# Padding of the routed expert rows: late per-expert pad writes replaced by an up-front fill of every region, with scatters gated on its progress

A Trainium2 kernel in raw Bass, reviewed for correctness before it was run.

## The reference

~~~python
import numpy as np
import jax
import jax.numpy as jnp
def _softmax(x, axis=-1):
    return jax.nn.softmax(x, axis=axis)
def _gelu(x):
    return jax.nn.gelu(x, approximate=True)
def _silu(x):
    return jax.nn.silu(x)
def _sigmoid(x):
    return jax.nn.sigmoid(x)
def _layernorm(x, axis=-1, eps=1e-05):
    m = jnp.mean(x, axis=axis, keepdims=True)
    v = jnp.var(x, axis=axis, keepdims=True)
    return (x - m) / jnp.sqrt(v + eps)
def _scatter_add(tgt, idx, src, axis=0):
    return tgt.at[idx].add(src)
def _segment_sum(src, seg, n):
    return jax.ops.segment_sum(src, seg, n)
kernel_name = 'mk_adaln_d1_jaxref_r8_9ac680'
def setup_inputs(seed: int=0):
    np.random.seed(seed)
    _w = jnp.asarray
    def _L0_attn_setup():
        import jax, jax.numpy as jnp
        import numpy as np
        B, S, D = (1, 512, 128)
        H, W = (16, 64)
        HD = D // H
        key = jax.random.key(seed)
        k1, k2, k3 = jax.random.split(key, 3)
        x = jax.random.normal(k1, (B, S, D), dtype=jnp.float32)
        w_qkv = jax.random.normal(k2, (D, 3 * D), dtype=jnp.float32) * 0.02
        w_out = jax.random.normal(k3, (D, D), dtype=jnp.float32) * 0.02
        return {'x': x, 'w_qkv': w_qkv, 'w_out': w_out}
    _L0_attn_in = _L0_attn_setup()
    def _L0_ffn_setup():
        import jax, jax.numpy as jnp
        import numpy as np
        DIM = 128
        HID = 352
        E = 8
        TOPK = 2
        B, S = (4, 128)
        key = jax.random.key(seed)
        k_x, k_g, k1, k2, k3 = jax.random.split(key, 5)
        scale_d = 1.0 / np.sqrt(DIM)
        scale_h = 1.0 / np.sqrt(HID)
        return {'x': jax.random.normal(k_x, (B, S, DIM), dtype=jnp.float32), 'Wg': jax.random.normal(k_g, (E, DIM), dtype=jnp.float32) * scale_d, 'W1': jax.random.normal(k1, (E, HID, DIM), dtype=jnp.float32) * scale_d, 'W3': jax.random.normal(k3, (E, HID, DIM), dtype=jnp.float32) * scale_d, 'W2': jax.random.normal(k2, (E, DIM, HID), dtype=jnp.float32) * scale_h}
    _L0_ffn_in = _L0_ffn_setup()
    _L0_c = _w((lambda *s: np.random.randn(*s).astype(np.float32) * 0.05)(8, 128))
    _L0_wmod = _w((lambda *s: np.random.randn(*s).astype(np.float32) * 0.05)(128, 6 * 128) * 128 ** (-0.5))
    _d = {'L0_attn_x': _L0_attn_in['x'], 'L0_attn_w_qkv': _L0_attn_in['w_qkv'], 'L0_attn_w_out': _L0_attn_in['w_out'], 'L0_ffn_Wg': _L0_ffn_in['Wg'], 'L0_ffn_W1': _L0_ffn_in['W1'], 'L0_ffn_W3': _L0_ffn_in['W3'], 'L0_ffn_W2': _L0_ffn_in['W2'], 'L0_c': _L0_c, 'L0_wmod': _L0_wmod}
    _x0 = _d['L0_attn_x']
    _d['L0_attn_x'] = jax.random.normal(jax.random.fold_in(jax.random.key(seed), 1), (8, 256, 128), dtype=_x0.dtype)
    del _x0
    return _d
def reference(L0_attn_x, L0_attn_w_qkv, L0_attn_w_out, L0_ffn_Wg, L0_ffn_W1, L0_ffn_W3, L0_ffn_W2, L0_c, L0_wmod):
    def _L0_attn_ref(x, w_qkv, w_out):
        import jax, jax.numpy as jnp
        import numpy as np
        B, S, D = (1, 512, 128)
        H, W = (16, 64)
        HD = D // H
        b, s, d = x.shape
        qkv = x @ w_qkv
        q, k, v = jnp.split(qkv, 3, axis=-1)
        to_heads = lambda t: t.reshape(b, s, H, HD).transpose(0, 2, 1, 3)
        q, k, v = map(to_heads, (q, k, v))
        C = s // W
        qc = q.reshape(b, H, C, W, HD)
        kc = k.reshape(b, H, C, W, HD)
        vc = v.reshape(b, H, C, W, HD)
        zero = jnp.zeros_like(kc[:, :, :1])
        k_prev = jnp.concatenate([zero, kc[:, :, :-1]], axis=2)
        v_prev = jnp.concatenate([jnp.zeros_like(vc[:, :, :1]), vc[:, :, :-1]], axis=2)
        kcat = jnp.concatenate([k_prev, kc], axis=3)
        vcat = jnp.concatenate([v_prev, vc], axis=3)
        scores = jnp.einsum('bhcqd,bhckd->bhcqk', qc, kcat) / HD ** 0.5
        wq = jnp.arange(W)
        jk = jnp.arange(2 * W)
        ci = jnp.arange(C)
        causal = wq[:, None] + W >= jk[None, :]
        valid = ci[:, None, None] * W + jk[None, None, :] - W >= 0
        mask = causal[None] & valid
        scores = jnp.where(mask[None, None], scores, -jnp.inf)
        attn = jax.nn.softmax(scores, axis=-1)
        out = jnp.einsum('bhcqk,bhckd->bhcqd', attn, vcat)
        out = out.reshape(b, H, s, HD).transpose(0, 2, 1, 3).reshape(b, s, d)
        return out @ w_out
    def _L0_ffn_ref(x, Wg, W1, W3, W2):
        import jax, jax.numpy as jnp
        import numpy as np
        DIM = 128
        HID = 352
        E = 8
        TOPK = 2
        B, S = (4, 128)
        Bsz, Ssz, D = x.shape
        xt = x.reshape(Bsz * Ssz, D)
        scores = xt @ Wg.T
        top_vals, top_idx = jax.lax.top_k(scores, TOPK)
        weights = jax.nn.softmax(top_vals, axis=-1)
        h1 = jnp.einsum('td,ehd->teh', xt, W1)
        h3 = jnp.einsum('td,ehd->teh', xt, W3)
        expert_out = jnp.einsum('teh,edh->ted', jax.nn.silu(h1) * h3, W2)
        idx = top_idx[:, :, None]
        sel = jnp.take_along_axis(expert_out, idx, axis=1)
        out = jnp.sum(sel * weights[:, :, None], axis=1)
        return out.reshape(Bsz, Ssz, D)
    x = L0_attn_x
    mod = (_silu(L0_c) @ L0_wmod).reshape(L0_c.shape[0], 6, 1, -1)
    sa, ca, ga, sb, cb, gb = (mod[:, 0], mod[:, 1], mod[:, 2], mod[:, 3], mod[:, 4], mod[:, 5])
    ga = (2 * (ga >= 0) - 1) * jnp.maximum(jnp.abs(ga), 0.25)
    gb = (2 * (gb >= 0) - 1) * jnp.maximum(jnp.abs(gb), 0.25)
    h = _layernorm(x, axis=-1) * (1 + ca) + sa
    x = x + ga * _L0_attn_ref(h, L0_attn_w_qkv, L0_attn_w_out)
    h = _layernorm(x, axis=-1) * (1 + cb) + sb
    x = x + gb * _L0_ffn_ref(h, L0_ffn_Wg, L0_ffn_W1, L0_ffn_W3, L0_ffn_W2)
    return x
_drawn_inputs = setup_inputs
def setup_inputs(seed=0):
    import zlib
    import numpy as np
    out = dict(_drawn_inputs(seed))
    spreads = {}
    factors = {'L0_attn_w_qkv': 8.0, 'L0_attn_w_out': 8.0}
    for name, (base, spread) in spreads.items():
        noise = np.random.default_rng([zlib.crc32(name.encode()), seed]).standard_normal(out[name].shape)
        drawn = base * np.exp(spread * noise) if base else spread * noise
        out[name] = jnp.asarray(drawn.astype(out[name].dtype))
    for name, factor in factors.items():
        out[name] = (out[name] * factor).astype(out[name].dtype)
    return out
~~~

## The kernel before

This version passed the check below.

Parts that the change does not touch are left out, as marked.

~~~python
from contextlib import ExitStack
import concourse.bass as bass
from concourse import mybir
F32 = mybir.dt.float32
BF16 = mybir.dt.bfloat16
I32 = mybir.dt.int32
U32 = mybir.dt.uint32
ALU = mybir.AluOpType
ACT = mybir.ActivationFunctionType
AX_X = mybir.AxisListType.X
P = 128
B, S, D = 8, 256, 128
H, W = 16, 64
HD = D // H
E, TOPK, HID = 8, 2, 352
EPS = 1e-5
NT = B * S // P
TOKENS = B * S
REGION = TOKENS + P
N_ROWS = E * REGION + P
N_SLOTS = -(-(TOPK * TOKENS // P + E - 1) // 4) * 4
COUNTED = B - 3
N_EARLY = (COUNTED * TOPK * S - E * (P - 1)) // P
N_LATE = N_SLOTS - N_EARLY
PARTS = B
PART = NT // PARTS
POOL_PARTS = (0, 2, 4, 6)
PAY = D + 1
HIDP = 384
KT = HIDP // P
WE = 2 * HID + KT * D
LANE = 40
WIN = W + S
OUT_OF_RANGE = 1.0e6
MASKED = -1.0e30
G = 2 * B
RCOLS = 72
CF = {}
CR = {}
CB = {}
def _columns(table, names):
    at = 0
    for name, n in names:
        table[name] = (at, at + n)
        at += n
    return at
N_CF = _columns(CF, [("ident", P), ("headmask", H), ("iota8", E), ("base8", E), ("tokid", 2 * NT),
                     ("padrow", PAY), ("half", NT)])
N_CR = _columns(CR, [("steps", E * NT), ("tri8", E * E), ("slot", N_LATE * E), ("region", E), ("fours", N_LATE // 4)])
N_CB = _columns(CB, [("ident", P), ("before", P), ("ones", P), ("region", E), ("late", 4 * W), ("none", 4 * W)])
CB_USED = CB["late"][0]
def build(nc, x, c_t, wqkv, wout, wmod, wg_t, we, cf, cr, cb, out):
    routed = nc.dram_tensor("routed", [N_ROWS, PAY], F32, kind="Internal").ap()
    ranked = nc.dram_tensor("ranked", [TOPK * TOKENS, D], F32, kind="Internal").ap()
    mod_rows = nc.dram_tensor("mod_rows", [B, 4 * D], F32, kind="Internal").ap()
    with ExitStack() as ctx:
        def sb(name, shape, dt=F32):
            return ctx.enter_context(nc.sbuf_tensor(name, shape, dt))
        def sem(name):
            return ctx.enter_context(nc.semaphore(name))
        pairs = [ctx.enter_context(nc.psum_tensor(f"pair{i}", [P, 1024], F32)) for i in range(4)]
        bank = [pairs[i // 2][:, (i % 2) * 512:(i % 2) * 512 + 512] for i in range(8)]
        X, Y, Z = pairs[0], pairs[1], pairs[2]
        Z0, Z1, M0, M1 = bank[4], bank[5], bank[6], bank[7]
        S_BANKS = (bank[0], bank[1], bank[2], bank[3])
        F_BANKS = (bank[0], bank[1], bank[4], bank[5])
        XT_BANK, H1_BANK, H3_BANK = bank[0], bank[1:3], bank[3:5]
        GT_BANK, Y_BANK = (bank[5], bank[7]), bank[6]
# ... lines 69 to 111 left out
        centred = sb("centred", [P, 2, D])
        pay = [sb(f"pay{i}", [P, 2, TOPK, PAY]) for i in range(2)]
        h2_t = sb("h2_t", [P, 2, P])
        sc8 = sb("sc8", [P, 2, E])
# ... lines 116 to 120 left out
        hot_2 = sb("hot_2", [P, E], BF16)
        hot_sum = sb("hot_sum", [P, E], BF16)
        junk = sb("junk", [P, 2, TOPK, E])
        row_u = [sb(f"row_u{i}", [P, 2 * TOPK], U32) for i in range(2)]
        ends = sb("ends", [1, E])
        n_e = sb("n_e", [1, E])
        cmp_e = sb("cmp_e", [1, E, NT])
        tiles_e = sb("tiles_e", [1, E])
        cum_m = sb("cum_m", [1, E, E])
        cum_e = sb("cum_e", [1, E])
        taken = sb("taken", [1, 1 + E])
        used = sb("used", [1, E + 1])
        jump = sb("jump", [1, E])
        hop = sb("hop", [1, E])
        ge = sb("ge", [1, N_LATE, E])
        ge_t = sb("ge_t", [1, N_LATE, E])
        slot_e = sb("slot_e", [1, N_LATE])
        slot_t = sb("slot_t", [1, N_LATE])
        fours = sb("fours", [1, 1])
        begun = sb("begun", [1, N_LATE // 4])
        table = sb("table", [1, 2 * N_SLOTS + E + 1], I32)
        xt_in = [sb(f"xt_in{i}", [P, PAY]) for i in range(4)]
        ix_u = [sb(f"ix_u{i}", [P, 1], U32) for i in range(4)]
        x_t = [sb(f"x_t{i}", [P, P]) for i in range(2)]
        act1 = [sb(f"act1_{i}", [P, HID]) for i in range(2)]
        gated = [sb(f"gated{i}", [P, HIDP]) for i in range(2)]
        gated_t = [sb(f"gated_t{i}", [P, HIDP]) for i in range(2)]
        y_sb = [sb(f"y_sb{i}", [P, D]) for i in range(4)]
        fin_y = sb("fin_y", [P, NT, TOPK, D])
        fin_b = sb("fin_b", [P, NT, D])
        ex = sb("ex", [P, NT])
        exd = sb("exd", [P, NT])
        w_hi = sb("w_hi", [P, NT])
        w_lo = sb("w_lo", [P, NT])
        def cf_(name, rows=P):
            a, z = CF[name]
            return cf_sb[0:rows, a:z]
        def cr_(name):
            a, z = CR[name]
            return cr_sb[:, a:z]
        def cb_(name):
            a, z = CB[name]
            return cb_sb[:, a:z]
        ident, ident_b, headmask = cf_("ident"), cb_("ident"), cf_("headmask")
        ones_b = cb_("ones")
        nd_high = nd[:, :, :, :].rearrange("p s j i -> p (s j i)").bitcast(BF16).rearrange(
            "p (s j i h) -> p s j i h", s=4, j=4, h=2)
        def group(t, j):
            return t[32 * j:32 * j + 32]
        def mod(b, which):
            return mod_bc[:, (b * 4 + which) * D:(b * 4 + which + 1) * D]
        def x_tile(t):
            return x_all[:, t, :]
        ld_c = sem("ld_c")
        ld_x0 = sem("ld_x0")
# ... lines 176 to 231 left out
        pay_ready = sem("pay_ready")
        h2t_done = sem("h2t_done")
        h2t_copied = sem("h2t_copied")
        gate_done = sem("gate_done")
        sc8_ready = sem("sc8_ready")
        top8_ready = sem("top8_ready")
        ix8_ready = sem("ix8_ready")
        hot1_ready = sem("hot1_ready")
        hot_ready = sem("hot_ready")
        hot2_ready = sem("hot2_ready")
        prefix_done = sem("prefix_done")
        junk_ready = sem("junk_ready")
        rows_ready = sem("rows_ready")
        scattered = [sem(f"scattered{i}") for i in range(2)]
        dve_link = sem("dve_link")
        count_done = sem("count_done")
        count_read = sem("count_read")
        table_ready = sem("table_ready")
        fours_counted = sem("fours_counted")
        fours_ready = sem("fours_ready")
        padded = [sem(f"padded{i}") for i in range(2)]
        xt_loaded = [sem(f"xt_loaded{i}") for i in range(4)]
        xt_done = sem("xt_done")
        xt_copied = sem("xt_copied")
        ix_ready = sem("ix_ready")
        h1_done = sem("h1_done")
        h3_done = sem("h3_done")
        act1_ready = sem("act1_ready")
        gated_ready = sem("gated_ready")
        gt_done = sem("gt_done")
        gt_copied = sem("gt_copied")
        ye_done = sem("ye_done")
        ye_copied = sem("ye_copied")
        y_out = [sem(f"y_out{i}") for i in range(4)]
        fin_in = [sem(f"fin_in{i}") for i in range(PARTS)]
        ex_ready = sem("ex_ready")
        w_ready = sem("w_ready")
        weighted = sem("weighted")
        summed = sem("summed")
        gated_part = [sem(f"gated_part{i}") for i in range(PARTS)]
        part_done = [sem(f"part_done{i}") for i in range(PARTS)]
        fin_out = sem("fin_out")
        block = ctx.enter_context(nc.Block())
        def counter(eng, name):
            r = eng.alloc_register(f"{name}_count")
            eng.reg_mov(r, 0)
            return r
        def finish_part(eng, i):
            part = slice(PART * i, PART * i + PART)
            gb = mod(i, 3).unsqueeze(1).to_broadcast([P, PART, D])
            eng.tensor_tensor(fin_b[:, part, :], fin_b[:, part, :], gb, ALU.mult).then_inc(gated_part[i], 1)
            eng.wait_ge(gated_part[i], 1)
            eng.tensor_tensor(fin_b[:, part, :], fin_b[:, part, :], x_all[:, part, :], ALU.add).then_inc(part_done[i], 1)
        def late_fours(eng):
            eng.wait_ge(fours_ready, 1)
            return eng.value_load(table[0:1, 2 * N_SLOTS + E:2 * N_SLOTS + E + 1],
                                  min_val=(TOPK * TOKENS // P - N_EARLY) // 4, max_val=N_LATE // 4)
        WARM = (8, 5)
        def pad(eng, e, done):
            row = eng.value_load(table[0:1, 2 * N_SLOTS + e:2 * N_SLOTS + e + 1], min_val=0, max_val=N_ROWS - P)
            eng.dma_start(routed[bass.ds(row, P), :], cf_("padrow")).then_inc(done, 16)
        ACT_PADS = (5, 6, 7)
        STAGES = (("x", 2), ("h", 1), ("t", 0), ("y", -1))
        LOOPED = N_EARLY - 3
        STRAIGHT = LOOPED + 4
        def over_slots(eng, step, aside=None):
            aside = aside or (lambda i, at: None)
            for s in range(-2, STRAIGHT):
                if s == STRAIGHT - 1:
                    n = late_fours(eng)
                step(s, s % 4, [c for c, d in STAGES if s + d >= 0], lambda at: aside(s + 2, at))
            with eng.Fori(1, n) as k:
                for r in range(4):
                    step(k * 4 + (LOOPED + r), (LOOPED + r) % 4, [c for c, _ in STAGES], lambda at: None)
            for r in range(4):
                step(n * 4 + (LOOPED + r), (LOOPED + r) % 4, [c for c, d in STAGES if d < 3 - r], lambda at: None)
        def after(s, n):
            return not isinstance(s, int) or s >= n
        @block.sync
        def _(sp):
            xv = x.rearrange("b (a p) d -> p (b a) d", p=P)
            sp.dma_start(x_all[:, 0:2, :], xv[:, 0:2, :]).then_inc(ld_x0, 16)
            sp.dma_start(ct_sb[:, :], c_t).then_inc(ld_c, 16)
            sp.dma_start(wmod_sb[:, 0:2 * D], wmod[:, 0:2 * D]).then_inc(ld_c, 16)
            sp.dma_start(cf_sb[:, :], cf).then_inc(ld_x0, 16)
            sp.dma_start(wqkv_sb[:, :], wqkv).then_inc(ld_w, 16)
            sp.dma_start(wmod_sb[:, 2 * D:6 * D], wmod[:, 2 * D:6 * D]).then_inc(ld_m, 16)
            sp.dma_start(cb_sb[:, :], cb[:, 0:CB_USED]).then_inc(ld_b, 16)
            la = CB["late"][0]
            for j in range(4):
                sp.dma_start(late32[32 * j:32 * j + 32, 0:W], cb[0:32, la:la + W]).then_inc(ld_b, 16)
                sp.dma_start(late32[32 * j:32 * j + 32, W:W + 32], cb[32:64, la + 32:la + W]).then_inc(ld_b, 16)
            sp.dma_start(x_all[:, 2:NT, :], xv[:, 2:NT, :]).then_inc(ld_x, 16)
            wv = wout.rearrange("(j r e) n -> r j e n", j=4, r=2)
            for r in range(2):
                sp.dma_start(wout_sb[64 * r:64 * r + 64, :], wv[r]).then_inc(ld_o, 16)
            sp.dma_start(wg_sb[:, :], wg_t).then_inc(ld_o, 16)
            sp.dma_start(cr_sb[:, :], cr).then_inc(ld_o, 16)
            sp.wait_ge(mod_done, 1)
            sp.dma_start(mod_rows, mod_s[:, :]).then_inc(mod_out, 16)
            sp.wait_ge(mod_out, 16)
            sp.dma_start(mod_bc[:, :], mod_rows.rearrange("b n -> (b n)").partition_broadcast(P)).then_inc(mod_in, 16)
            sp.dma_start(we_sb[:, :], we).then_inc(ld_e, 16)
            def load(s, r):
                if after(s, 4):
                    sp.wait_ge(xt_done, s - 3)
                    sp.wait_ge(ix_ready, s - 3)
                row = sp.value_load(table[0:1, bass.ds(s, 1)], min_val=0, max_val=N_ROWS - P)
                sp.dma_start(xt_in[r][:, :], routed[bass.ds(row, P), :]).then_inc(xt_loaded[r], 16)
            sp.wait_ge(table_ready, 1)
            for r in range(2):
                sp.wait_ge(scattered[r], 16 + 64 * ((COUNTED + 1 - r) // 2))
            for s in range(N_EARLY):
                load(s, s % 4)
            sp.wait_ge(table_ready, 2)
            sp_pads = [e for e in range(E) if e not in ACT_PADS]
            for e in sp_pads:
                pad(sp, e, padded[0])
            sp.wait_ge(padded[0], 16 * len(sp_pads))
            sp.wait_ge(padded[1], 16 * len(ACT_PADS))
            for r in scattered:
                sp.wait_ge(r, 16 + 64 * (B // 2))
            n_fours = late_fours(sp)
            with sp.Fori(N_EARLY // 4, n_fours + N_EARLY // 4) as k:
                for r in range(4):
                    load(k * 4 + r, r)
            for r in range(4):
                sp.wait_ge(y_out[r], n_fours * 16 + 4 * N_EARLY)
            rv = ranked.rearrange("(t p k) d -> p t (k d)", k=TOPK, p=P)
            for i in range(PARTS):
                part = slice(PART * i, PART * (i + 1))
                sp.dma_start(fin_y[:, part, :, :].rearrange("p t k d -> p t (k d)"),
                             rv[:, part, :]).then_inc(fin_in[i], 16)
            ov = out.rearrange("b (a p) d -> p (b a) d", p=P)
            for i in range(PARTS):
                part = slice(PART * i, PART * (i + 1))
                sp.wait_ge(part_done[i], 1)
                sp.dma_start(ov[:, part, :], fin_b[:, part, :]).then_inc(fin_out, 16)
            sp.wait_ge(fin_out, 16 * PARTS)
        @block.tensor
        def _(pe):
            mm = pe.matmul
            def warm_up(n):
# ... lines 375 to 389 left out
            def scores(g):
# ... lines 391 to 394 left out
                if g >= 1:
                    pe.wait_ge(max_y, g)
                late = late32[:, 0:W].unsqueeze(1).to_broadcast([P, 4, W])
                later = late32[:, W:W + 32].unsqueeze(1).to_broadcast([P, 4, 32])
                for a in range(2):
                    for j in range(4):
# ... lines 401 to 425 left out
            def scores_t(g):
# ... lines 427 to 447 left out
                for j in range(4):
                    one = group(ident_b, j)[:, 32 * j:32 * j + 32].unsqueeze(1).to_broadcast([32, 8, 32])
                    fv = F_BANKS[j].rearrange("p (s q) -> p s q", s=8)
                    mm(fv[64:128, :, 0:32], group(late32, j)[:, 0:W], one, start=False, stop=False,
                       skip_group_check=True)
                for j in range(4):
                    one = group(ident_b, j)[:, 32 * j:32 * j + 32].unsqueeze(1).to_broadcast([32, 8, 32])
                    fv = F_BANKS[j].rearrange("p (s q) -> p s q", s=8)
                    last = mm(fv[96:128, :, 32:64], group(late32, j)[:, W:W + 32], one, start=False, stop=True,
# ... lines 457 to 500 left out
            GATE_AT, PREFIX_AT = 4 * RCOLS, 2 * P
# ... lines 502 to 519 left out
            def period0(b):
# ... lines 521 to 544 left out
                if b < B:
                    if b + 1 < B:
                        pe.wait_ge(v_copied, b + 2)
                    else:
                        pe.wait_ge(count_read, 1)
                    neg_max_t(2 * b + 1)
# ... lines 551 to 597 left out
            pe.wait_ge(ld_e, 16)
            pe.wait_ge(table_ready, 1)
            w_at = [pe.alloc_register(f"w_at{q}") for q in range(4)]
            def weights(q, at, n):
                w = pe.snap(w_at[q], min_val=0, max_val=(E - 1) * WE)
                return we_sb[:, bass.ds(w + at, n)]
            def step(s, r, stages, aside):
                if "h" in stages:
# ... lines 606 to 611 left out
                if "x" in stages:
                    q = (r + 2) % 4
                    if isinstance(s, int) and s + 2 == N_EARLY:
                        pe.wait_ge(table_ready, 2)
                    pe.reg_load(w_at[q], table[0:1, bass.ds(s + (2 + N_SLOTS), 1)])
                    pe.wait_ge(xt_loaded[q], (s + 2 - q) * 4 + 16)
                    aside("before x")
# ... lines 619 to 676 left out
        def _(act):
# ... lines 678 to 686 left out
            def copy_qk(b):
# ... lines 688 to 693 left out
                act.activation(q_sb[:, :], M0[:, 0:S], ACT.Copy, scale=float(HD) ** -0.5).then_inc(q_copied, 1)
                act.copy(k_to[:, 0:W], M0[:, S:S + 1].to_broadcast([P, W]))
                act.copy(k_to[:, W:WIN], M0[:, S:2 * S]).then_inc(k_copied, 1)
            def copy_v(b):
# ... lines 698 to 700 left out
            def exp_to(g, half):
                src, done = (X, exp_x) if half == 0 else (Z, exp_z)
                act.wait_ge(f_done, g + 1)
                act.activation(pt[:, 2 * half:2 * half + 2, :].rearrange("p j k -> p (j k)"), src[:, :],
                               ACT.Exp).then_inc(done, 1)
            def copy_neg_max(g):
                act.wait_ge(t_done, g + 1)
# ... lines 708 to 768 left out
                    act.wait_ge(xt_done, s + 3)
                    if after(s, 0):
                        act.wait_ge(h3_done, s + 1)
                    act.copy(x_t[r % 2][:, :], XT_BANK[:, 0:P]).then_inc(xt_copied, 1)
                if "y" in stages:
                    q = (r - 1) % 4
                    act.wait_ge(ye_done, s)
                    if after(s, 5):
                        act.wait_ge(y_out[q], (s - 1 - q) * 4)
                    act.copy(y_sb[q][:, :], Y_BANK[:, 0:D]).then_inc(ye_copied, 1)
                aside("a")
            def aside(i, at):
                if i == 0:
                    copy_pay(B - 2)
                if i == 1:
                    copy_on_t(B - 1, XT_BANK)
                if i == 4:
                    copy_pay(B - 1)
                if i == 5:
                    copy_h2t(B - 1, XT_BANK)
                if i == 11:
                    act.wait_ge(table_ready, 2)
                    for e in ACT_PADS:
                        pad(act, e, padded[1])
            over_slots(act, step, aside)
            act.wait_ge(ex_ready, 1)
            act.activation(ex[:, :], exd[:, :], ACT.Exp).then_inc(ex_ready, 1)
            act.wait_ge(w_ready, 1)
            for i in range(PARTS):
                act.wait_ge(fin_in[i], 16)
                for t in range(PART * i, PART * (i + 1)):
                    last = act.activation(fin_b[:, t, :], fin_y[:, t, 1, :], ACT.Copy, scale=w_lo[:, t:t + 1])
                last.then_inc(weighted, 1)
        @block.vector
        def _(dve):
            links = [0]
            def link(ins):
                links[0] += 1
                ins.then_inc(dve_link, 1)
                dve.wait_ge(dve_link, links[0])
            dve.memset(idle[:, :], 0.0).then_inc(idle_ready, 1)
            dve.memset(h_t[:, 0:W], 0.0)
            dve.memset(nd[:, :, :, :].rearrange("p s j i -> p (s j i)"), 0.0)
            for i in range(2):
# ... lines 813 to 832 left out
            def neg_max(g):
                dve.wait_ge(s_done, g + 1)
                if g >= 1:
                    dve.wait_ge(t_done, g)
                for half, (src, done) in enumerate(((X, max_x), (Y, max_y))):
                    dve.tensor_reduce(nd[:, :, 2 * half:2 * half + 2, 0].rearrange("p s j -> p j s"),
                                      src[:, :].rearrange("p (j s k) -> p j s k", j=2, s=4), AX_X, ALU.max,
                                      negate=True).then_inc(done, 1)
                dve.wait_ge(max_y, g + 1)
                dve.tensor_tensor(nd[:, :, :, 1], nd[:, :, :, 0], nd_high[:, :, :, 0, 1],
# ... lines 843 to 846 left out
            def divide_output(e):
# ... lines 848 to 851 left out
                dve.tensor_tensor(o_n[:, :, :].rearrange("p a (r g d) -> p (a r) g d", r=2, g=8),
                                  rv[:, :, 0:64].rearrange("p x (g d) -> p x g d", g=8),
                                  rden[:, :, :].unsqueeze(3).to_broadcast([P, 4, 8, HD]),
                                  ALU.mult).then_inc(on_ready, 1)
            def add_residual(e, m):
# ... lines 857 to 877 left out
            def modulate_2(e):
                par = e % 2
                dve.wait_ge(scattered[par], (e // 2) * 64 + 16)
                dve.tensor_copy(pay[par][:, :, :, D],
                                cf_("tokid")[:, e * 4:e * 4 + 4].rearrange("p (a k) -> p a k", a=2))
                dve.wait_ge(rstd2_ready, e + 1)
                dve.wait_ge(centred_ready, e + 1)
# ... lines 885 to 889 left out
            GATE_AT, PREFIX_AT = 4 * RCOLS, 2 * P
            def choose_experts(e, m):
# ... lines 892 to 903 left out
                dve.wait_ge(ix8_ready, e + 1)
                dve.tensor_tensor(hot[:, :, :, :], ix8[:, :, 0:TOPK].unsqueeze(3).to_broadcast([P, 2, TOPK, E]),
                                  cf_("iota8").unsqueeze(1).unsqueeze(1).to_broadcast([P, 2, TOPK, E]),
                                  ALU.is_equal).then_inc(hot1_ready, 1)
                dve.wait_ge(hot1_ready, e + 1)
                dve.tensor_tensor(hot_b[:, :, :], hot[:, :, 0, :], hot[:, :, 1, :], ALU.add).then_inc(hot_ready, 1)
                dve.wait_ge(hot_ready, e + 1)
                dve.tensor_tensor(hot_2[:, :], hot_b[:, 0, :], hot_b[:, 1, :], ALU.add).then_inc(hot2_ready, 1)
            def place_rows(e, m):
                dve.wait_ge(prefix_done, e + 1)
                dve.tensor_tensor(junk[:, :, :, :], hot[:, :, :, :],
                                  m[:, PREFIX_AT:PREFIX_AT + 2 * E].rearrange("p (a e) -> p a e", a=2).unsqueeze(2)
                                  .to_broadcast([P, 2, TOPK, E]), ALU.mult).then_inc(junk_ready, 1)
            def choose_rows(e):
                dve.wait_ge(hot2_ready, e + 1)
                dve.tensor_tensor(hot_sum[:, :], hot_sum[:, :], hot_2[:, :], ALU.add)
                dve.wait_ge(junk_ready, e + 1)
                with nc.allow_low_precision(reason="one term of a sum is not zero, and whole"):
                    dve.tensor_reduce(row_u[e % 2][:, :], junk[:, :, :, :].rearrange("p a k e -> p (a k) e"), AX_X,
                                      ALU.add).then_inc(rows_ready, 1)
            def read_counts(m, n):
                dve.wait_ge(count_done, n)
                dve.tensor_copy(ends[:, :], m[0:1, 0:E]).then_inc(count_read, 1)
            def table_tiles(early):
                dve.wait_ge(count_read, 1 if early else 2)
                link(dve.scalar_tensor_tensor(out=n_e[:, :], in0=ends[:, :], scalar=float(P - 1) if early else 0.0,
                                              in1=cf_("base8", 1), op0=ALU.subtract, op1=ALU.subtract))
                if not early:
                    dve.tensor_copy(table[:, 2 * N_SLOTS:2 * N_SLOTS + E], ends[:, :])
                link(dve.tensor_tensor(cmp_e[:, :, :], n_e[:, :].unsqueeze(2).to_broadcast([1, E, NT]),
                                       cr_("steps").rearrange("p (e j) -> p e j", e=E), ALU.is_gt))
                link(dve.tensor_reduce(tiles_e[:, :], cmp_e[:, :, :], AX_X, ALU.add))
                if not early:
                    link(dve.tensor_tensor(tiles_e[:, :], tiles_e[:, :], used[:, 0:E], ALU.subtract))
            def table_sums(early):
                link(dve.tensor_tensor(cum_m[:, :, :], cr_("tri8").rearrange("p (e f) -> p e f", e=E),
                                       tiles_e[:, :].unsqueeze(1).to_broadcast([1, E, E]), ALU.mult))
                dve.tensor_tensor(jump[:, :], cr_("region") if early else hop[:, :], tiles_e[:, :], ALU.subtract)
                link(dve.tensor_reduce(cum_e[:, :], cum_m[:, :, :], AX_X, ALU.add))
            def table_passed(n):
                slots = cr_("slot").rearrange("p (s e) -> p s e", e=E)[:, 0:n, :]
                link(dve.tensor_tensor(ge[:, 0:n, :], slots, cum_e[:, :].unsqueeze(1).to_broadcast([1, n, E]), ALU.is_ge))
                dve.tensor_reduce(slot_e[:, 0:n], ge[:, 0:n, :], AX_X, ALU.add)
                link(dve.tensor_tensor(ge_t[:, 0:n, :], ge[:, 0:n, :], jump[:, :].unsqueeze(1).to_broadcast([1, n, E]),
                                       ALU.mult))
            def table_rows(n, first):
                link(dve.tensor_reduce(slot_t[:, 0:n], ge_t[:, 0:n, :], AX_X, ALU.add))
                dve.tensor_scalar(slot_e[:, 0:n], slot_e[:, 0:n], float(E - 1), None, ALU.min)
                slots = cr_("slot").rearrange("p (s e) -> p s e", e=E)[:, 0:n, 0]
                link(dve.scalar_tensor_tensor(out=slot_t[:, 0:n], in0=slot_t[:, 0:n], scalar=used[:, 0:1], in1=slots,
                                              op0=ALU.add, op1=ALU.add))
                dve.tensor_scalar(table[:, N_SLOTS + first:N_SLOTS + first + n], slot_e[:, 0:n], float(WE), None, ALU.mult)
                dve.tensor_scalar(table[:, first:first + n], slot_t[:, 0:n], float(E * REGION // P), float(P),
                                  ALU.min, ALU.mult).then_inc(table_ready, 1)
            def table_used():
                link(dve.tensor_scalar(taken[:, 1:], cum_e[:, :], float(N_EARLY), None, ALU.min))
# ... lines 960 to 982 left out
            dve.wait_ge(q_copied, 1)
            dve.tensor_tensor(qm[0][:, 2:4, :], q_sb[:, :].unsqueeze(1).to_broadcast([P, 2, S]),
                              quadmask[:, 2:4].unsqueeze(2).to_broadcast([P, 2, S]), ALU.mult).then_inc(qm_dve, 1)
            dve.wait_ge(ld_x, 16)
            norm_stats(2, 2)
# ... lines 988 to 995 left out
            def period0(b):
# ... lines 997 to 1008 left out
                if b + 2 < B:
                    norm(b + 2, 3 if b < 2 else 4 if b < 4 else 5)
            def period1(b):
                if b + 1 < B:
# ... lines 1013 to 1045 left out
            def aside(i, at):
# ... lines 1047 to 1063 left out
                if i == 7 and at == "a":
                    choose_experts(B - 1, XT_BANK)
                if i == 9:
                    if at == "a":
                        read_counts(XT_BANK, 2)
                        place_rows(B - 1, XT_BANK)
                    if at == "b":
                        choose_rows(B - 1)
                        table_tiles(False)
                    if at == "c":
                        table_sums(False)
                if i == 10:
                    if at == "a":
                        table_passed(N_LATE)
                    if at == "c":
                        table_rows(N_LATE, N_EARLY)
                        link(dve.tensor_scalar(begun[:, :], cr_("fours"), cum_e[:, E - 1:E], None, ALU.is_lt))
                        dve.tensor_reduce(fours[:, :], begun[:, :], AX_X, ALU.add).then_inc(fours_counted, 1)
                if i == 11 and at == "c":
                    dve.wait_ge(fours_counted, 1)
                    dve.tensor_copy(table[:, 2 * N_SLOTS + E:], fours[:, :]).then_inc(fours_ready, 1)
                    difference()
            def step(s, r, stages, aside):
                aside("a")
                if "h" in stages:
                    n = (r + 1) % 2
                    dve.wait_ge(h3_done, s + 2)
                    dve.wait_ge(act1_ready, s + 2)
                    if after(s, 1):
                        dve.wait_ge(gt_done, s)
                    dve.tensor_tensor(gated[n][:, 0:HID], H3_BANK[n][:, 0:HID], act1[n][:, :],
                                      ALU.mult).then_inc(gated_ready, 1)
                aside("b")
                if "h" in stages:
                    q = (r + 1) % 4
                    dve.wait_ge(xt_loaded[q], (s + 1 - q) * 4 + 16)
                    if after(s, 3):
                        dve.wait_ge(y_out[q], (s + 1 - q) * 4)
                    dve.tensor_copy(ix_u[q][:, :], xt_in[q][:, D:D + 1]).then_inc(ix_ready, 1)
                if "t" in stages:
                    dve.wait_ge(gt_done, s + 1)
# ... lines 1105 to 1110 left out
            for i in range(PARTS):
# ... lines 1112 to 1115 left out
                last.then_inc(summed, 1)
                if i not in POOL_PARTS:
                    dve.wait_ge(summed, i + 1)
                    finish_part(dve, i)
        @block.gpsimd
        def _(pool):
# ... lines 1122 to 1129 left out
                pool.memset(v[0:W, 0:H, 3 * HD:4 * HD], 0.0).then_inc(lanes_zeroed, 1)
            pool.wait_ge(lanes_zeroed, 6)
            def inv_std(count, t, n):
                pool.wait_ge(var_ready, count)
                pool.tensor_tensor(rstd[:, t:t + n], veps[:, t:t + n], cf_("half")[:, 0:n], ALU.pow).then_inc(rstd_ready, 1)
            def inv_std2(e):
                pool.wait_ge(var2_ready, e + 1)
                pool.tensor_tensor(rstd2[:, :], veps2[:, :], cf_("half")[:, 0:2], ALU.pow).then_inc(rstd2_ready, 1)
            def gate_wout(b):
                if b >= 1:
                    pool.wait_ge(y_done, b)
                pool.tensor_tensor(wout_g[:, :], wout_sb[:, :], mod(b, 0), ALU.mult).then_inc(woutg_ready, 1)
            def mask_q(b, quads):
                pool.wait_ge(q_copied, b + 1)
                if b >= 2:
                    pool.wait_ge(f_done, 2 * b - 2)
                pool.tensor_tensor(qm[b % 2][:, 0:quads, :], q_sb[:, :].unsqueeze(1).to_broadcast([P, quads, S]),
                                   quadmask[:, 0:quads].unsqueeze(2).to_broadcast([P, quads, S]),
                                   ALU.mult).then_inc(qm_pool, 1)
            def rows_chosen(e):
                pool.wait_ge(rows_ready, e + 1)
                pool.wait_ge(pay_ready, e + 1)
            def scatter_tile(e, p):
                for k in range(TOPK):
                    at = bass.IndirectOffsetOnAxis(ap=row_u[e % 2][:, 2 * p + k:2 * p + k + 1], axis=0)
                    pool.indirect_dma_start(routed[:, :], at, pay[e % 2][:, p, k, :], None).then_inc(scattered[e % 2], 16)
            def scatter(e):
                rows_chosen(e)
                for p in range(2):
                    scatter_tile(e, p)
            pool.wait_ge(ld_x0, 32)
            inv_std(1, 0, 2)
            block4 = ident.rearrange("p (j k d) -> p j k d", j=4, k=4)
            pool.tensor_copy(perm_o[:, 0:64].rearrange("p (j k d) -> p j k d", j=4, k=2), block4[:, :, 0:2, :])
            pool.tensor_copy(perm_o[:, 64:RCOLS].rearrange("p (j k) -> p j k", j=4),
                             block4[:, :, 2:4, 0]).then_inc(perm_ready, 1)
            pool.wait_ge(quad_ready, 1)
            mask_q(0, 2)
            inv_std(2, 2, 2)
            pool.wait_ge(ld_o, 64)
            for p in range(2):
                pool.dma_start(routed[E * REGION + p * W:E * REGION + (p + 1) * W, :],
                               cf_("padrow", W)).then_inc(scattered[p], 16)
            inv_std(3, 4, 4)
            for b in range(B):
# ... lines 1175 to 1187 left out
            def store(s, q):
# ... lines 1189 to 1191 left out
                pool.wait_ge(ix_ready, slots)
                pool.indirect_dma_start(ranked[:, :], bass.IndirectOffsetOnAxis(ap=ix_u[q][:, 0:1], axis=0),
                                        y_sb[q][:, :], None, bounds_check=TOPK * TOKENS - 1,
                                        oob_is_err=False).then_inc(y_out[q], 16)
# ... lines 1196 to 1214 left out
def constants():
    import numpy as np
    f = np.zeros((P, N_CF), np.float32)
    put = lambda name, a: f.__setitem__((slice(None), slice(*CF[name])), np.broadcast_to(a, (P, CF[name][1] - CF[name][0])))
    row = np.arange(P)[:, None]
    put("ident", np.eye(P))
    put("headmask", row // HD == np.arange(H))
    put("iota8", np.arange(E))
    put("base8", np.arange(E) * REGION)
    put("tokid", (np.arange(2 * NT) // 2 * P + row) * TOPK + np.arange(2 * NT) % 2)
    put("padrow", np.where(np.arange(PAY) == D, OUT_OF_RANGE, 0.0))
    put("half", -0.5)
    v = np.zeros((1, N_CR), np.float32)
    put = lambda name, a: v.__setitem__((slice(None), slice(*CR[name])), a)
    put("steps", np.tile(np.arange(NT) * P, E))
    put("tri8", (np.arange(E) <= np.arange(E)[:, None]).ravel())
    put("slot", np.repeat(np.arange(N_LATE), E))
    put("fours", np.arange(N_LATE // 4) * 4)
    put("region", np.where(np.arange(E) < E - 1, REGION // P, 2 * E * REGION // P))
    g = np.zeros((P, N_CB), np.float32)
    put = lambda name, a: g.__setitem__((slice(None), slice(*CB[name])), np.reshape(a, (P, -1)))
    put("ident", np.eye(P))
    put("before", row < np.arange(P))
    put("region", np.tile(np.arange(E) * (REGION // P), (P, 1)))
    put("ones", np.ones((P, P)))
    late = np.where(np.arange(W) > row % W, MASKED, 0.0)
    put("late", np.repeat(late[:, None], 4, 1))
    put("none", np.full((P, 4 * W), MASKED))
    return f, v, g.astype(mybir.dt.np(BF16))
def kernel(L0_attn_x, L0_attn_w_qkv, L0_attn_w_out, L0_ffn_Wg, L0_ffn_W1, L0_ffn_W3, L0_ffn_W2, L0_c, L0_wmod):
    import numpy as np
# ... lines 1246 to 1259 left out
    args = {k: nc.dram_tensor(k, w.shape, mybir.dt.from_np(w.dtype), kind="ExternalInput").ap()
            for k, w in arrays.items()}
    out = nc.dram_tensor("out", [B, S, D], F32, kind="ExternalOutput").ap()
    build(nc, out=out, **args)
    r = run_bass_kernel_spmd(nc, [arrays], core_ids=[0])
    return r.results[0]["out"]
~~~

## The change

The change takes the pad writes off the late path, where they had to wait for the final expert counts. The sync engine now fills all eight expert regions of `routed` with `padrow` early, in 17 DMAs that each cover 128 rows of every region. The scatter of batch e waits only for the first 2(e+1) fills, batch 7's for all 17, because a batch of 256 tokens adds at most 256 rows to an expert. The per-expert end rows leave `table`, and the Activation engine no longer issues pads.

~~~diff
--- before.py
+++ after.py
@@ -137,9 +137,9 @@
         slot_e = sb("slot_e", [1, N_LATE])
         slot_t = sb("slot_t", [1, N_LATE])
         fours = sb("fours", [1, 1])
         begun = sb("begun", [1, N_LATE // 4])
-        table = sb("table", [1, 2 * N_SLOTS + E + 1], I32)
+        table = sb("table", [1, 2 * N_SLOTS + 1], I32)
         xt_in = [sb(f"xt_in{i}", [P, PAY]) for i in range(4)]
         ix_u = [sb(f"ix_u{i}", [P, 1], U32) for i in range(4)]
         x_t = [sb(f"x_t{i}", [P, P]) for i in range(2)]
         act1 = [sb(f"act1_{i}", [P, HID]) for i in range(2)]
@@ -248,9 +248,9 @@
         count_read = sem("count_read")
         table_ready = sem("table_ready")
         fours_counted = sem("fours_counted")
         fours_ready = sem("fours_ready")
-        padded = [sem(f"padded{i}") for i in range(2)]
+        filled = sem("filled")
         xt_loaded = [sem(f"xt_loaded{i}") for i in range(4)]
         xt_done = sem("xt_done")
         xt_copied = sem("xt_copied")
         ix_ready = sem("ix_ready")
@@ -283,15 +283,12 @@
             eng.wait_ge(gated_part[i], 1)
             eng.tensor_tensor(fin_b[:, part, :], fin_b[:, part, :], x_all[:, part, :], ALU.add).then_inc(part_done[i], 1)
         def late_fours(eng):
             eng.wait_ge(fours_ready, 1)
-            return eng.value_load(table[0:1, 2 * N_SLOTS + E:2 * N_SLOTS + E + 1],
+            return eng.value_load(table[0:1, 2 * N_SLOTS:2 * N_SLOTS + 1],
                                   min_val=(TOPK * TOKENS // P - N_EARLY) // 4, max_val=N_LATE // 4)
         WARM = (8, 5)
-        def pad(eng, e, done):
-            row = eng.value_load(table[0:1, 2 * N_SLOTS + e:2 * N_SLOTS + e + 1], min_val=0, max_val=N_ROWS - P)
-            eng.dma_start(routed[bass.ds(row, P), :], cf_("padrow")).then_inc(done, 16)
-        ACT_PADS = (5, 6, 7)
+        FILLS = REGION // P
         STAGES = (("x", 2), ("h", 1), ("t", 0), ("y", -1))
         LOOPED = N_EARLY - 3
         STRAIGHT = LOOPED + 4
         def over_slots(eng, step, aside=None):
@@ -331,27 +328,27 @@
             sp.dma_start(mod_rows, mod_s[:, :]).then_inc(mod_out, 16)
             sp.wait_ge(mod_out, 16)
             sp.dma_start(mod_bc[:, :], mod_rows.rearrange("b n -> (b n)").partition_broadcast(P)).then_inc(mod_in, 16)
             sp.dma_start(we_sb[:, :], we).then_inc(ld_e, 16)
+            rows = routed[0:E * REGION, :].rearrange("(e r) c -> r e c", e=E)
+            for k in range(FILLS):
+                sp.dma_start(rows[k * P:(k + 1) * P, :, :],
+                             cf_("padrow").unsqueeze(1).to_broadcast([P, E, PAY])).then_inc(filled, 16)
             def load(s, r):
                 if after(s, 4):
                     sp.wait_ge(xt_done, s - 3)
                     sp.wait_ge(ix_ready, s - 3)
                 row = sp.value_load(table[0:1, bass.ds(s, 1)], min_val=0, max_val=N_ROWS - P)
                 sp.dma_start(xt_in[r][:, :], routed[bass.ds(row, P), :]).then_inc(xt_loaded[r], 16)
             sp.wait_ge(table_ready, 1)
+            sp.wait_ge(filled, 16 * FILLS)
             for r in range(2):
                 sp.wait_ge(scattered[r], 16 + 64 * ((COUNTED + 1 - r) // 2))
             for s in range(N_EARLY):
                 load(s, s % 4)
-            sp.wait_ge(table_ready, 2)
-            sp_pads = [e for e in range(E) if e not in ACT_PADS]
-            for e in sp_pads:
-                pad(sp, e, padded[0])
-            sp.wait_ge(padded[0], 16 * len(sp_pads))
-            sp.wait_ge(padded[1], 16 * len(ACT_PADS))
             for r in scattered:
                 sp.wait_ge(r, 16 + 64 * (B // 2))
+            sp.wait_ge(table_ready, 2)
             n_fours = late_fours(sp)
             with sp.Fori(N_EARLY // 4, n_fours + N_EARLY // 4) as k:
                 for r in range(4):
                     load(k * 4 + r, r)
@@ -785,12 +782,8 @@
                 if i == 4:
                     copy_pay(B - 1)
                 if i == 5:
                     copy_h2t(B - 1, XT_BANK)
-                if i == 11:
-                    act.wait_ge(table_ready, 2)
-                    for e in ACT_PADS:
-                        pad(act, e, padded[1])
             over_slots(act, step, aside)
             act.wait_ge(ex_ready, 1)
             act.activation(ex[:, :], exd[:, :], ACT.Exp).then_inc(ex_ready, 1)
             act.wait_ge(w_ready, 1)
@@ -927,10 +920,8 @@
             def table_tiles(early):
                 dve.wait_ge(count_read, 1 if early else 2)
                 link(dve.scalar_tensor_tensor(out=n_e[:, :], in0=ends[:, :], scalar=float(P - 1) if early else 0.0,
                                               in1=cf_("base8", 1), op0=ALU.subtract, op1=ALU.subtract))
-                if not early:
-                    dve.tensor_copy(table[:, 2 * N_SLOTS:2 * N_SLOTS + E], ends[:, :])
                 link(dve.tensor_tensor(cmp_e[:, :, :], n_e[:, :].unsqueeze(2).to_broadcast([1, E, NT]),
                                        cr_("steps").rearrange("p (e j) -> p e j", e=E), ALU.is_gt))
                 link(dve.tensor_reduce(tiles_e[:, :], cmp_e[:, :, :], AX_X, ALU.add))
                 if not early:
@@ -1080,9 +1071,9 @@
                         link(dve.tensor_scalar(begun[:, :], cr_("fours"), cum_e[:, E - 1:E], None, ALU.is_lt))
                         dve.tensor_reduce(fours[:, :], begun[:, :], AX_X, ALU.add).then_inc(fours_counted, 1)
                 if i == 11 and at == "c":
                     dve.wait_ge(fours_counted, 1)
-                    dve.tensor_copy(table[:, 2 * N_SLOTS + E:], fours[:, :]).then_inc(fours_ready, 1)
+                    dve.tensor_copy(table[:, 2 * N_SLOTS:], fours[:, :]).then_inc(fours_ready, 1)
                     difference()
             def step(s, r, stages, aside):
                 aside("a")
                 if "h" in stages:
@@ -1146,8 +1137,9 @@
                 pool.tensor_tensor(qm[b % 2][:, 0:quads, :], q_sb[:, :].unsqueeze(1).to_broadcast([P, quads, S]),
                                    quadmask[:, 0:quads].unsqueeze(2).to_broadcast([P, quads, S]),
                                    ALU.mult).then_inc(qm_pool, 1)
             def rows_chosen(e):
+                pool.wait_ge(filled, 16 * (2 * (e + 1) if e + 1 < B else FILLS))
                 pool.wait_ge(rows_ready, e + 1)
                 pool.wait_ge(pay_ready, e + 1)
             def scatter_tile(e, p):
                 for k in range(TOPK):
~~~

## The check

The check is the build for the chip, then a run in the instruction-level simulator with its race detector on. The run must end, and the outputs must be finite and agree with the reference within bounds. The ways it can end:

A. it passes
B. a data race: two accesses to the same memory (SBUF, PSUM or DRAM) that nothing orders, a PSUM bank conflict among them
C. a semaphore race: a wait that different increments can meet, or an increment or clear that is not ordered with a wait and can change what the wait sees
D. deadlock or hang: instructions wait on each other for ever, whether the build finds the cycle, the simulator stops, or the run times out
E. NaN or inf turns up in an output or on the way
F. wrong values: finite, but they differ from the reference by more than the check allows
G. a read of memory that was never written or still holds another tile's data, or an access out of bounds
H. the build refuses the kernel: no space, an operand or instruction that the hardware rules do not allow, or a check of the builder such as low-precision accumulation
I. the chip stops the program with an error

## The review, before the run

**Fill against scatter in `routed`.** SP writes `rows[k * P:(k + 1) * P, :, :]` for k = 0..16. Pool later scatters payload into the same rows. A fill that lands after a scatter would replace a token with padding, so the order is essential.

The row arithmetic is right. Top-2 experts of a token are distinct, so after batch e an expert holds at most 256(e+1) rows, which is 2(e+1) chunks. Batch 6 needs 14 fills, and batch 7 waits for all 17.

**The semaphore `filled`.** For the scatters of batches 0 to 5 the only order is `pool.wait_ge(filled, 16 * (2 * (e + 1) if e + 1 < B else FILLS))`. SP issues all 17 fills back to back, with no wait between them, onto one semaphore.

The thresholds for e = 0..6 are 32, 64, …, 224, while the total is 272. Both sides have 128 as the slowest dimension, so each fill runs on 16 DMA engines, each adding 1 when its share lands. The Trainium skill's DMA page says completion is not FIFO per issuing engine, and that later DMAs' increments can fill the count of an earlier one.

For e = 0, 15 increments from fill 0, 16 from fill 1 and one from fill 2 make 32 while part of fill 0 is outstanding. The value 32 does not identify fills 0 and 1. Seven of the eight Pool waits have this form.

The visible older code avoids partial counts on a shared semaphore:
- `scattered` is split by parity. `modulate_2` waits `(e // 2) * 64 + 16`, the whole count issued so far for that parity, before another batch can be issued.
- `xt_loaded` and `y_out` have four semaphores each.
- `fin_in` has one per part, although SP issues those eight DMAs in sequence.
- `ld_o` is waited at 64, its full total.

This wait is the place that deserves the least trust. A detector that checks which increments can satisfy a wait should object here. If it does not, it may report the DRAM overlap instead.

**SP's own wait.** `sp.wait_ge(filled, 16 * FILLS)` is 272 = 17 × 16, the full count. Early loads therefore see every fill landed. Late loads also wait for both `scattered` totals, 16 + 64 × 4 = 272. Safe.

**Source of the fills.** `cf_("padrow")` comes from the DMA on `ld_x0`. SP does not wait for `ld_x0`; it has only `mod_done` and `mod_out`. That is ordered if the engine signalling `mod_done` has already observed `ld_x0` at 32. The norm work needs x and Pool explicitly waits for 32, so this is likely. The lines that would prove it are left out, which leaves a smaller data-race risk.

**Padding semantics.** Rows past an expert's end keep `OUT_OF_RANGE` in column D, so the bounded store drops them. The spare tile at `E * REGION` is still written by Pool and lies outside the fill range. REGION = 2176 = 17 × 128, so coverage is exact and no late tile reads unwritten rows.

**Table.** It shrinks to `2 * N_SLOTS + 1`. The writer uses `table[:, 2 * N_SLOTS:]` and `late_fours` reads the same word after `fours_ready`. `ends` is still consumed by `n_e`. SP still waits `table_ready` 2 before the late loads.

**Deadlock.** The fills depend on `mod_done` and `mod_out`, neither of which needs a scatter. Pool waits on SP, and SP reaches its `scattered` waits only after issuing every fill. No cycle is visible. Removing `padded` removes both its increments and its waits.

**Build rules.** Each fill is a three-dimensional access: 128 partitions, 8 repeats at step 0 on the source, and 129 contiguous floats. It is a plain fp32 copy. The partition is in dimension 0, and no destination element repeats. There are about 64 data descriptors per engine, far below the limit. Safe.

**Numerics.** No arithmetic on values changes, apart from the removed copy of `ends`.

Chances: A 13%, B 13%, C 66%, D 2%, E 1%, F 2%, G 1%, H 2%, I 0%.

Forecast: C

## The result

The version failed with a semaphore race.

~~~text
SemaphoreRace: Pool (I-5336) waits for semaphore $179 filled >= 32, which can be met by SP (I-77) (incremented it to 16), SP (I-78) (incremented it to 32) and also by SP (I-92) (incremented it to 256), SP (I-93) (incremented it to 272): on hardware the wait may pass after either.
~~~

## The repair

A later version passed the same check. Against the failing version:

~~~diff
--- before.py
+++ after.py
@@ -243,19 +243,19 @@
         junk_ready = sem("junk_ready")
         rows_ready = sem("rows_ready")
         scattered = [sem(f"scattered{i}") for i in range(2)]
         dve_link = sem("dve_link")
         count_done = sem("count_done")
         count_read = sem("count_read")
         table_ready = sem("table_ready")
         fours_counted = sem("fours_counted")
         fours_ready = sem("fours_ready")
-        filled = sem("filled")
+        filled = [sem(f"filled{i}") for i in range(B)]
         xt_loaded = [sem(f"xt_loaded{i}") for i in range(4)]
         xt_done = sem("xt_done")
         xt_copied = sem("xt_copied")
         ix_ready = sem("ix_ready")
         h1_done = sem("h1_done")
         h3_done = sem("h3_done")
         act1_ready = sem("act1_ready")
         gated_ready = sem("gated_ready")
         gt_done = sem("gt_done")
@@ -282,18 +282,20 @@
             eng.tensor_tensor(fin_b[:, part, :], fin_b[:, part, :], gb, ALU.mult).then_inc(gated_part[i], 1)
             eng.wait_ge(gated_part[i], 1)
             eng.tensor_tensor(fin_b[:, part, :], fin_b[:, part, :], x_all[:, part, :], ALU.add).then_inc(part_done[i], 1)
         def late_fours(eng):
             eng.wait_ge(fours_ready, 1)
             return eng.value_load(table[0:1, 2 * N_SLOTS:2 * N_SLOTS + 1],
                                   min_val=(TOPK * TOKENS // P - N_EARLY) // 4, max_val=N_LATE // 4)
         WARM = (8, 5)
         FILLS = REGION // P
+        def fills_in(i):
+            return 2 if i + 1 < B else FILLS - 2 * (B - 1)
         STAGES = (("x", 2), ("h", 1), ("t", 0), ("y", -1))
         LOOPED = N_EARLY - 3
         STRAIGHT = LOOPED + 4
         def over_slots(eng, step, aside=None):
             aside = aside or (lambda i, at: None)
             for s in range(-2, STRAIGHT):
                 if s == STRAIGHT - 1:
                     n = late_fours(eng)
                 step(s, s % 4, [c for c, d in STAGES if s + d >= 0], lambda at: aside(s + 2, at))
@@ -326,27 +328,28 @@
             sp.dma_start(cr_sb[:, :], cr).then_inc(ld_o, 16)
             sp.wait_ge(mod_done, 1)
             sp.dma_start(mod_rows, mod_s[:, :]).then_inc(mod_out, 16)
             sp.wait_ge(mod_out, 16)
             sp.dma_start(mod_bc[:, :], mod_rows.rearrange("b n -> (b n)").partition_broadcast(P)).then_inc(mod_in, 16)
             sp.dma_start(we_sb[:, :], we).then_inc(ld_e, 16)
             rows = routed[0:E * REGION, :].rearrange("(e r) c -> r e c", e=E)
             for k in range(FILLS):
                 sp.dma_start(rows[k * P:(k + 1) * P, :, :],
-                             cf_("padrow").unsqueeze(1).to_broadcast([P, E, PAY])).then_inc(filled, 16)
+                             cf_("padrow").unsqueeze(1).to_broadcast([P, E, PAY])).then_inc(filled[min(k // 2, B - 1)], 16)
             def load(s, r):
                 if after(s, 4):
                     sp.wait_ge(xt_done, s - 3)
                     sp.wait_ge(ix_ready, s - 3)
                 row = sp.value_load(table[0:1, bass.ds(s, 1)], min_val=0, max_val=N_ROWS - P)
                 sp.dma_start(xt_in[r][:, :], routed[bass.ds(row, P), :]).then_inc(xt_loaded[r], 16)
             sp.wait_ge(table_ready, 1)
-            sp.wait_ge(filled, 16 * FILLS)
+            for i in range(B):
+                sp.wait_ge(filled[i], 16 * fills_in(i))
             for r in range(2):
                 sp.wait_ge(scattered[r], 16 + 64 * ((COUNTED + 1 - r) // 2))
             for s in range(N_EARLY):
                 load(s, s % 4)
             for r in scattered:
                 sp.wait_ge(r, 16 + 64 * (B // 2))
             sp.wait_ge(table_ready, 2)
             n_fours = late_fours(sp)
             with sp.Fori(N_EARLY // 4, n_fours + N_EARLY // 4) as k:
@@ -1132,19 +1135,19 @@
                 pool.tensor_tensor(wout_g[:, :], wout_sb[:, :], mod(b, 0), ALU.mult).then_inc(woutg_ready, 1)
             def mask_q(b, quads):
                 pool.wait_ge(q_copied, b + 1)
                 if b >= 2:
                     pool.wait_ge(f_done, 2 * b - 2)
                 pool.tensor_tensor(qm[b % 2][:, 0:quads, :], q_sb[:, :].unsqueeze(1).to_broadcast([P, quads, S]),
                                    quadmask[:, 0:quads].unsqueeze(2).to_broadcast([P, quads, S]),
                                    ALU.mult).then_inc(qm_pool, 1)
             def rows_chosen(e):
-                pool.wait_ge(filled, 16 * (2 * (e + 1) if e + 1 < B else FILLS))
+                pool.wait_ge(filled[e], 16 * fills_in(e))
                 pool.wait_ge(rows_ready, e + 1)
                 pool.wait_ge(pay_ready, e + 1)
             def scatter_tile(e, p):
                 for k in range(TOPK):
                     at = bass.IndirectOffsetOnAxis(ap=row_u[e % 2][:, 2 * p + k:2 * p + k + 1], axis=0)
                     pool.indirect_dma_start(routed[:, :], at, pay[e % 2][:, p, k, :], None).then_inc(scattered[e % 2], 16)
             def scatter(e):
                 rows_chosen(e)
                 for p in range(2):
~~~

## Which parts matter

Each of these was run through the same check:

- only the part of the repair at lines 291 to 291 (from `STAGES = (("x", 2), ("h", 1), ("t", 0), ("y", -1))`) of the failing version: failed with a semaphore race, as before

## Why

The fault lies in one semaphore, `filled`, used with rising partial counts. SP issues the 17 fills (`FILLS = REGION // P` = 2176 / 128) back to back. Each ends in `.then_inc(filled, 16)`, and no wait stands between them. Pool then waits in `rows_chosen` with `pool.wait_ge(filled, 16 * (2 * (e + 1) if e + 1 < B else FILLS))`. The thresholds are 32, 64, …, 224 for e = 0 to 6 and 272 for e = 7.

The author's intent needs 32 to mean that fills 0 and 1 have landed. It means only that 32 of 272 possible increments have arrived.

The message names the e = 0 wait, since only e = 0 gives 32. The tool's counter values identify the fills:
- I-77 reaches 16 and I-78 reaches 32, so they are k = 0 and k = 1.
- I-92 reaches 256 and I-93 reaches 272, so they are k = 15 and k = 16.

All 17 may be in flight together. The detector allows two late fills to supply the 32 as well as the two early ones. If engines that run ahead bring `filled` to 32 while one engine still owes its part of fill 0, batch 0 could scatter payload rows over a chunk that fill 0 had yet to finish writing. The padding would then land on top of the payload.

The waits for e = 1 to 6 have the same form; the printed message names the first. The e = 7 wait and SP's `sp.wait_ge(filled, 16 * FILLS)` ask for all 272, which no smaller set of the fills can reach. They are sound.

The repair gives each batch its own semaphore.
- `filled = [sem(f"filled{i}") for i in range(B)]` together with `filled[min(k // 2, B - 1)]` puts fills 0 and 1 on semaphore 0, 2 and 3 on semaphore 1, and so on. Fills 14, 15 and 16 go on semaphore 7.
- `fills_in(i)` returns 2 for i = 0 to 6 and 17 − 14 = 3 for i = 7. The sum is 17, so no fill is left out.
- `pool.wait_ge(filled[e], 16 * fills_in(e))` now asks for the full total of its semaphore, 32 or 48. Only the named fills can meet it, and all of them must.

Batch e needs chunks 0 to 2e + 1. It gets the earlier ones because Pool has already passed the waits for earlier batches. That rests on Pool calling `rows_chosen` in batch order; the batch loop is left out, and the passing run agrees with it.

This is a cure and not a way to silence the check: the count that Pool waits for now implies that its chunks have landed. The scatters may still start before all fills are done.

SP's loop over the eight semaphores keeps its old meaning. It had to change only because `filled` became a list. The helper `fills_in` does nothing by itself: the run with only that part failed as before. The other changed lines depend on one another, and no other subset was run.

The smaller table, the removed `padded` semaphores and Activation's lost pads play no part. The repair leaves them as they are, and that version passes.

The evidence does not settle whether the detector would also have reported an overlap in `routed` once past this message.

## On a chip

The fault can do harm on a chip: by the Trainium skill's DMA page, 16 engines finish their shares independently, so engines that run ahead can bring `filled` to 32 while one engine still owes its part of fill 0. That late share could overwrite a scattered token row with `padrow`, giving wrong output with no error. Whether Pool reaches the wait early enough for this is not shown.

## The review in hindsight

The review named the fault, the wait and the letter. The deciding step was to set the thresholds "32, 64, …, 224" against a total of 272 and to note that SP issues the fills "with no wait between them, onto one semaphore". It then separated the seven partial Pool waits from the full-count ones, and it rightly called SP's own wait safe.

Its worked example has a flaw. It gives "15 increments from fill 0, 16 from fill 1 and one from fill 2". The DMA page says that an engine's increment lands only after every earlier write from that engine. The engine that still owes its share of fill 0 therefore cannot have counted for fill 1. A possible sum is 15 from fill 0, 15 from fill 1 and 2 from fill 2. The conclusion stands.

Its smaller doubt, that SP reads `padrow` without waiting for `ld_x0`, is answered by the repair. That version issues the fills at the same place, adds no such wait, and passes.

## What to carry to other kernels

When several DMAs that may be in flight together increment one semaphore, a wait for less than the full count that can be issued before it passes does not by itself identify which of them have landed. For every wait on a DMA semaphore, ask whether an increment beyond the threshold can be issued before the wait has passed. If it can, and nothing holds its issue until the counted increments have all landed (as `modulate_2` does for `scattered`), give each group of transfers that is waited for separately its own semaphore and wait for that group's full total. Check this first when late, gated writes are replaced by a burst of early ones that consumers follow by progress.
